# Query projection split into two 64-row PE tiles over two PSUM banks, and the row-max turn issued as a tiled matmul

A Trainium2 kernel in raw Bass, reviewed for correctness before it was run.

## The reference

~~~python
import numpy as np
import jax
import jax.numpy as jnp
def _softmax(x, axis=-1):
    return jax.nn.softmax(x, axis=axis)
def _gelu(x):
    return jax.nn.gelu(x, approximate=True)
def _silu(x):
    return jax.nn.silu(x)
def _sigmoid(x):
    return jax.nn.sigmoid(x)
def _layernorm(x, axis=-1, eps=1e-05):
    m = jnp.mean(x, axis=axis, keepdims=True)
    v = jnp.var(x, axis=axis, keepdims=True)
    return (x - m) / jnp.sqrt(v + eps)
def _scatter_add(tgt, idx, src, axis=0):
    return tgt.at[idx].add(src)
def _segment_sum(src, seg, n):
    return jax.ops.segment_sum(src, seg, n)
kernel_name = 'mk_macaron_d1_jaxref_r8_6863ba'
def setup_inputs(seed: int=0):
    np.random.seed(seed)
    _w = jnp.asarray
    def _L0_attn_setup():
        import jax, jax.numpy as jnp
        import numpy as np
        D_MODEL, H, DK, DV = (128, 16, 64, 64)
        key = jax.random.key(seed)
        ks = jax.random.split(key, 9)
        s = lambda fan_in: 1.0 / np.sqrt(fan_in)
        return {'x': jax.random.normal(ks[0], (2, 256, D_MODEL), dtype=jnp.float32), 'Wq': jax.random.uniform(ks[1], (D_MODEL, H * DK), jnp.float32, -s(D_MODEL), s(D_MODEL)), 'bq': jax.random.uniform(ks[2], (H * DK,), jnp.float32, -s(D_MODEL), s(D_MODEL)), 'Wk': jax.random.uniform(ks[3], (D_MODEL, DK), jnp.float32, -s(D_MODEL), s(D_MODEL)), 'bk': jax.random.uniform(ks[4], (DK,), jnp.float32, -s(D_MODEL), s(D_MODEL)), 'Wv': jax.random.uniform(ks[5], (D_MODEL, DV), jnp.float32, -s(D_MODEL), s(D_MODEL)), 'bv': jax.random.uniform(ks[6], (DV,), jnp.float32, -s(D_MODEL), s(D_MODEL)), 'Wo': jax.random.uniform(ks[7], (H * DV, D_MODEL), jnp.float32, -s(H * DV), s(H * DV)), 'bo': jax.random.uniform(ks[8], (D_MODEL,), jnp.float32, -s(H * DV), s(H * DV))}
    _L0_attn_in = _L0_attn_setup()
    def _L0_ffn_setup():
        import jax, jax.numpy as jnp
        import numpy as np
        K = 2
        key = jax.random.key(seed)
        ks = jax.random.split(key, 9)
        B, S, D, O, E = (4, 128, 128, 128, 8)
        sc = 0.02
        return {'x': jax.random.normal(ks[0], (B, S, D), dtype=jnp.float32), 'gate_w': jax.random.normal(ks[1], (D, E), dtype=jnp.float32) * sc, 'gate_b': jax.random.normal(ks[2], (E,), dtype=jnp.float32) * sc, 'w1': jax.random.normal(ks[3], (E, D, O), dtype=jnp.float32) * sc, 'b1': jax.random.normal(ks[4], (E, O), dtype=jnp.float32) * sc, 'w2': jax.random.normal(ks[5], (E, O, O), dtype=jnp.float32) * sc, 'b2': jax.random.normal(ks[6], (E, O), dtype=jnp.float32) * sc, 'w3': jax.random.normal(ks[7], (E, O, O), dtype=jnp.float32) * sc, 'b3': jax.random.normal(ks[8], (E, O), dtype=jnp.float32) * sc}
    _L0_ffn_in = _L0_ffn_setup()
    _d = {'L0_attn_x': _L0_attn_in['x'], 'L0_attn_Wq': _L0_attn_in['Wq'], 'L0_attn_bq': _L0_attn_in['bq'], 'L0_attn_Wk': _L0_attn_in['Wk'], 'L0_attn_bk': _L0_attn_in['bk'], 'L0_attn_Wv': _L0_attn_in['Wv'], 'L0_attn_bv': _L0_attn_in['bv'], 'L0_attn_Wo': _L0_attn_in['Wo'], 'L0_attn_bo': _L0_attn_in['bo'], 'L0_ffn_gate_w': _L0_ffn_in['gate_w'], 'L0_ffn_gate_b': _L0_ffn_in['gate_b'], 'L0_ffn_w1': _L0_ffn_in['w1'], 'L0_ffn_b1': _L0_ffn_in['b1'], 'L0_ffn_w2': _L0_ffn_in['w2'], 'L0_ffn_b2': _L0_ffn_in['b2'], 'L0_ffn_w3': _L0_ffn_in['w3'], 'L0_ffn_b3': _L0_ffn_in['b3']}
    _x0 = _d['L0_attn_x']
    _d['L0_attn_x'] = jax.random.normal(jax.random.fold_in(jax.random.key(seed), 1), (8, 512, 128), dtype=_x0.dtype)
    del _x0
    return _d
def reference(L0_attn_x, L0_attn_Wq, L0_attn_bq, L0_attn_Wk, L0_attn_bk, L0_attn_Wv, L0_attn_bv, L0_attn_Wo, L0_attn_bo, L0_ffn_gate_w, L0_ffn_gate_b, L0_ffn_w1, L0_ffn_b1, L0_ffn_w2, L0_ffn_b2, L0_ffn_w3, L0_ffn_b3):
    def _L0_attn_ref(x, Wq, bq, Wk, bk, Wv, bv, Wo, bo):
        import jax, jax.numpy as jnp
        import numpy as np
        D_MODEL, H, DK, DV = (128, 16, 64, 64)
        B, S, _ = x.shape
        q = (x @ Wq + bq).reshape(B, S, H, DK)
        k = x @ Wk + bk
        v = x @ Wv + bv
        scores = jnp.einsum('bshd,btd->bhst', q, k) / np.sqrt(DK).astype(x.dtype)
        w = jax.nn.softmax(scores, axis=-1)
        out = jnp.einsum('bhst,btd->bshd', w, v).reshape(B, S, H * DV)
        return out @ Wo + bo
    def _L0_ffn_ref(x, gate_w, gate_b, w1, b1, w2, b2, w3, b3):
        import jax, jax.numpy as jnp
        import numpy as np
        K = 2
        E = gate_w.shape[-1]
        logits = jnp.einsum('bsd,de->bse', x, gate_w) + gate_b
        probs = jax.nn.softmax(logits, axis=1)
        vals, idx = jax.lax.top_k(probs, K)
        h = jax.nn.relu(jnp.einsum('bsd,edo->ebso', x, w1) + b1[:, None, None, :])
        h = jax.nn.relu(jnp.einsum('ebso,eop->ebsp', h, w2) + b2[:, None, None, :])
        y = jax.nn.relu(jnp.einsum('ebso,eop->ebsp', h, w3) + b3[:, None, None, :])
        onehot = jax.nn.one_hot(idx, E, dtype=x.dtype)
        w_tok = jnp.einsum('bske,bsk->bse', onehot, vals)
        ind = onehot.max(axis=2)
        v = jnp.einsum('ebso,bse->eo', y, w_tok)
        out = jnp.einsum('bse,eo->bso', ind, v)
        return out
    x = L0_attn_x
    x = x + 0.5 * _L0_ffn_ref(_layernorm(x, axis=-1), L0_ffn_gate_w, L0_ffn_gate_b, L0_ffn_w1, L0_ffn_b1, L0_ffn_w2, L0_ffn_b2, L0_ffn_w3, L0_ffn_b3)
    x = x + _L0_attn_ref(_layernorm(x, axis=-1), L0_attn_Wq, L0_attn_bq, L0_attn_Wk, L0_attn_bk, L0_attn_Wv, L0_attn_bv, L0_attn_Wo, L0_attn_bo)
    x = x + 0.5 * _L0_ffn_ref(_layernorm(x, axis=-1), L0_ffn_gate_w, L0_ffn_gate_b, L0_ffn_w1, L0_ffn_b1, L0_ffn_w2, L0_ffn_b2, L0_ffn_w3, L0_ffn_b3)
    return x
_drawn_inputs = setup_inputs
def setup_inputs(seed=0):
    import zlib
    import numpy as np
    out = dict(_drawn_inputs(seed))
    spreads = {}
    factors = {'L0_attn_Wq': 4.941,
     'L0_attn_bq': 8.0,
     'L0_attn_Wk': 5.005,
     'L0_attn_bk': 64.0,
     'L0_attn_Wv': 2.986,
     'L0_attn_bo': 9.178,
     'L0_ffn_gate_b': 64.0,
     'L0_ffn_w1': 8.0,
     'L0_ffn_b1': 8.0,
     'L0_ffn_w2': 8.0,
     'L0_ffn_b2': 8.0,
     'L0_ffn_w3': 4.378,
     'L0_attn_bv': 4.343}
    for name, (base, spread) in spreads.items():
        noise = np.random.default_rng([zlib.crc32(name.encode()), seed]).standard_normal(out[name].shape)
        drawn = base * np.exp(spread * noise) if base else spread * noise
        out[name] = jnp.asarray(drawn.astype(out[name].dtype))
    for name, factor in factors.items():
        out[name] = (out[name] * factor).astype(out[name].dtype)
    return out
~~~

## The kernel before

This version passed the check below.

Parts that the change does not touch are left out, as marked.

~~~python
from contextlib import ExitStack
import concourse.bass as bass
from concourse import mybir
F32 = mybir.dt.float32
F32R = mybir.dt.float32r
ALU = mybir.AluOpType
ACT = mybir.ActivationFunctionType
AX = mybir.AxisListType
P = 128
EPS = 1e-5
def wait(engine, semaphore, value):
    if isinstance(value, int) and value <= 0:
        return
    engine.wait_ge(semaphore, value)
def at(start, count=1):
    return slice(start, start + count) if isinstance(start, int) else bass.ds(start, count)
def macaron_kernel(nc, x, Wq, bq, Wk, bk, Wv, bv, Wo, bo, gate_w, gate_b, w1, b1, w2, b2, w3, b3, out):
    B, S, D = x.shape
    E = gate_w.shape[1]
    DK = Wk.shape[1]
    H = Wq.shape[1] // DK
    TPB = S // P
    NT = B * TPB
    NCH = H * DK // P
    SLOT = 32
    GROUPS = B // TPB
    QUADS = H // TPB
    HPQ = H // QUADS
    PAIRS = HPQ // 2
    UNITS = PAIRS * TPB
    NQ = B * QUADS
    NU = B // 2 * E
    SCALE = float(DK) ** -0.5
    assert D == P and E == 8 and DK == 64 and TPB == 4 and HPQ == 4
    with ExitStack() as ctx:
        def sb(name, shape, dt=F32):
            return ctx.enter_context(nc.sbuf_tensor(name, shape, dt))
        def sem(name):
            return ctx.enter_context(nc.semaphore(name))
# ... lines 40 to 64 left out
        PU = sb("P_wb", [P, UNITS, 2, S])
# ... lines 66 to 73 left out
        US = sb("sum_picksT", [P, 2, PAIRS, 2, S])
# ... lines 75 to 77 left out
        VB = t2[:, 1, :].rearrange("p (j d) -> p j d", j=TPB)
# ... lines 79 to 85 left out
        wd = nc.dram_tensor("wd", [GROUPS, E, TPB, TPB, P], F32, kind="Internal").ap()
        brow = wb1[0:ROWS, 4, 0:P]
        R = sb("R", [P, 3 * E, S], F32R)
        QH, QL = (R[:, TPB * u:TPB * (u + 1), :].rearrange("p (g c) s -> p g c s", g=2) for u in range(2))
        XA = R[:, 2 * TPB:2 * TPB + 2, :]
        KH = R[:, 2 * TPB + 2:2 * TPB + 4, :]
        KL = R[:, 2 * TPB + 4:2 * TPB + 6, :]
        NEG = sb("NEG", [P, P], F32R)
# ... lines 94 to 97 left out
        OT = sb("OT_xnT", [P, NCH, S])
        OZ = sb("OZ", [P, 2, PAIRS, S])
        SZ = sb("SZ", [P, S])
        zrc = sb("zrc", [HPQ * 16, 2, S // 16])
        zc, rc = zrc[:, 0, :], zrc[:, 1, :]
        rzd = nc.dram_tensor("rzd", [2, 2, PAIRS, S], F32, kind="Internal").ap()
# ... lines 104 to 106 left out
        PT = picksT.rearrange("p u b t -> p (u b t)").rearrange("p (n s) -> p n s", s=S)
# ... lines 108 to 115 left out
        GW = (({"prs": lg0[:, :], "wT": turned_w(0)}, second_group),
              ({"lgs": lg0[:, :], "prs": lg0[:, :], "wT": wTs[:, :]}, second_group))
        exT = yT
        MR = sb("MR", [P, 2, PAIRS, S], F32R)
# ... lines 120 to 126 left out
        def pair(name):
            return ctx.enter_context(nc.psum_tensor(name, [P, 2, 512], F32))
# ... lines 129 to 156 left out
        F = [ffn_sems(0), ffn_sems(1)]
# ... lines 158 to 179 left out
        def ring_table():
            uses, drained_by = {}, []
            def use(name, *drains):
                assert name not in uses
                uses[name] = len(drained_by)
                drained_by.append(drains)
            def slot(name):
                return (uses[name] + 1) % len(ring)
            def wait_drained(engine, name):
                if uses[name] >= len(ring):
                    for semaphore, value in drained_by[uses[name] - len(ring)]:
                        engine.wait_ge(semaphore, value)
            return use, slot, wait_drained
        use0, slot0, wait_drained0 = ring_table()
        use, slot, wait_drained = ring_table()
        def order(g):
            todo = []
# ... lines 197 to 215 left out
        EARLY = {(NQ - 9, 0): [("turn", 0)], (NQ - 9, 1): [("logits", 0), ("turn", 1)], (NQ - 8, 0): [("logits", 1), ("turn", 2)],
                 (NQ - 8, 1): [("logits", 2), ("turn", 3)], (NQ - 7, 0): [("logits", 3)], (NQ - 4, 0): [("probs", 0)],
                 (NQ - 3, 0): [("picks", 0)]}
        EARLY_NORMALS = {NQ - 10: (0,), NQ - 9: (1, 2), NQ - 8: (3,)}
        MOMENTS4 = NQ - 12
        PROBS0, CHOICE0 = NQ - 7, NQ - 4
        EARLY_DRAINS = {"logits": lambda b: (F[1]["lgs_rows"], b + 1), "turn": lambda b: (s_ex, b + 1),
# ... lines 223 to 240 left out
        MISC_DRAINS = {"x_turn": lambda b: (s_xtd, b + 1), "k": lambda b: (s_kl, b + 1),
# ... lines 242 to 283 left out
        TAIL = {0: [("reciprocals", NQ - 1), ("turn", 2), ("normal", 3)],
# ... lines 285 to 325 left out
        UNIT_USES = {"layer1": lambda f, u: [(F[f]["h1_ready"], u + 1)], "layer2": lambda f, u: [(F[f]["relu2_done"], 2 * u + 2)],
# ... lines 327 to 359 left out
        PARTS = [slice(0, 2 * TPB), slice(2 * TPB, NT // 2), slice(NT // 2, NT), slice(0, TPB), slice(TPB, 3 * TPB), slice(3 * TPB, NT), slice(0, NT // 2),
                 slice(NT // 2, NT - TPB), slice(NT - TPB, NT)]
        @block.sync
        def _(sp):
# ... lines 364 to 381 left out
            for c in range(2):
                sp.dma_start(wks[:, DK * c:DK * (c + 1)], Wk).then_inc(s_wa, 16)
            sp.dma_start(wvs[:, :], Wv).then_inc(s_wa, 16)
            sp.dma_start(bvb[:, :], bv.partition_broadcast(P)).then_inc(s_wa, 16)
            def load_wb(f, p, e):
                half = slice(2 * (p % 2), 2 * (p % 2) + 2)
                sp.dma_start(PU[:, e, :, :].rearrange("p h s -> p (h s)"), wd[p // 2, e, half, :, :]
                             .rearrange("o j p -> (o j p)").partition_broadcast(P)).then_inc(s_wb[e], 16)
# ... lines 390 to 393 left out
            def later_weights(f):
                s = F[f]
                for p in range(1, B // 2):
                    for e in range(E):
                        sp.wait_ge(s["l3_drained"], E * (p - 1) + e + 1)
                        if p == GROUPS and e == 0:
                            send_weights(f, 1, GW[f][1]["wT"])
                            sp.wait_ge(s["wd_written"], 16 * 2)
# ... lines 402 to 408 left out
            def late_weights():
                sp.wait_ge(F[1]["wd_written"], 16)
                def first(e):
                    sp.wait_ge(s_pv, UNITS * (NQ - 1) + e + 1)
                    sp.wait_ge(s_ua, (TPB - 1) * (PAIRS * (NQ - 1) + e // TPB) + max(e % TPB, 1))
                    load_wb(1, 0, e)
                first(0)
                first(1)
                spread_sums(NQ - 1)
                first(2)
                first(3)
                send_reciprocals(NQ - 1)
                for e in range(TPB, E):
                    first(e)
                later_weights(1)
            def place_half(c):
                wait(sp, s_mt, c + 1)
                for par in range(2):
                    sp.dma_start(MR[DK * par:DK * par + 1, 0, c, :].rearrange("o (j s) -> o j s", j=TPB).bitcast(F32),
                                 mT[TPB * par:TPB * (par + 1), :].bitcast(F32)).then_inc(s_mrow, 16)
            def place_max_row(g):
                wait(sp, s_mt, g + 2)
                for par in range(2):
                    sp.dma_start(MR[DK * par:DK * par + 1, g % 2, :, :].rearrange("o c (j s) -> o (c j) s", j=TPB).bitcast(F32),
                                 mT[UNITS * par:UNITS * (par + 1), :].bitcast(F32)).then_inc(s_mrow, 16)
            def spread_sums(g):
                wait(sp, s_sz, g + 1)
# ... lines 436 to 439 left out
            def send_reciprocals(g):
# ... lines 441 to 443 left out
                wait(sp, s_sc, g - 1)
                for par in range(2):
                    sp.dma_start(rzb[DK * par:DK * (par + 1), g % 2, :, :], rzd[g % 2, par].partition_broadcast(DK)
                                 ).then_inc(s_rzb, 16)
            def attention():
# ... lines 449 to 468 left out
        def _(pool):
            pool.memset(ident[:, :], 0.0).then_inc(s_id0, 1)
            pool.wait_ge(s_id0, 1)
            pool.affine_select(out=ident[:, :], in_=ident[:, :], compare_op=ALU.not_equal, fill=1.0, base=0,
                               pattern=[[-1, P]], channel_multiplier=1).then_inc(s_id, 1)
            def add_exp(g, c):
                for t in range(1, TPB):
                    pool.wait_ge(s_exp, UNITS * g + TPB * c + t + 1)
                    if t == 1:
                        wait(pool, s_sf, g - 1)
                        first = PU[:, TPB * c, :, :]
                    else:
                        pool.wait_ge(s_ua, (TPB - 1) * (PAIRS * g + c) + t - 1)
                        first = US[:, g % 2, c, :, :]
                    pool.tensor_tensor(US[:, g % 2, c, :, :], first, PU[:, TPB * c + t, :, :], ALU.add).then_inc(s_ua, 1)
            def xa_low(b):
                pool.wait_ge(s_xtd, b + 1)
                pool.tensor_tensor(XA[:, 1, :], xaT, XA[:, 0, :].bitcast(F32), ALU.subtract).then_inc(s_xal, 1)
            def weight_low(k):
                pool.wait_ge(s_wh, k + 1)
                hi, lo = (wqhi[:, :], wqlo[:, :]) if k == 3 else (
                    t[:, k, :, :].rearrange("p e o -> p (e o)") for t in (whi, wlo))
                pool.tensor_tensor(lo, wraw[k], hi.bitcast(F32), ALU.subtract).then_inc(s_wl, 1)
# ... lines 492 to 495 left out
            def minus_ones():
                pool.memset(NEG[:, :].bitcast(F32), 0.0).then_inc(s_neg, 1)
                for par in range(2):
                    pool.wait_ge(s_neg, par + 1)
                    pool.memset(NEG[DK * par:DK * par + 1, :].bitcast(F32), -1.0).then_inc(s_neg, 1)
                pool.wait_ge(s_neg, 3)
            def head():
# ... lines 503 to 527 left out
            def attention():
# ... lines 529 to 533 left out
                for g in range(NQ):
                    for c in range(PAIRS):
                        add_exp(g, c)
                    if g % QUADS == 1 and g // QUADS + 1 < B:
                        xa_low(g // QUADS + 1)
            minus_ones()
            head()
# ... lines 541 to 545 left out
        def _(pe):
            def warm(bank, count):
                for _ in range(count):
                    pe.transpose(bank[:, 0:P], ident[:, :], ident[:, :])
            pe.wait_ge(s_id, 1)
            warm(turned_bank(2), 36)
            pe.wait_ge(s_rows, 16 * 7)
            pe.transpose(head_pair("rows")[:, 0, 0:ROWS], brow[:, :], ident[0:ROWS, 0:ROWS]).then_inc(s_bt, 1)
            def product(pair, layer, e, high, low, low_ready=None):
                for k in range(2):
                    pe.matmul(pair[:, k, :], whi[:, layer, e, :], high[:, k, :], start=True, stop=False)
                for k in range(2):
                    pe.matmul(pair[:, k, :], wlo[:, layer, e, :], high[:, k, :], start=False, stop=False)
                for k in range(2):
                    if low_ready is not None:
                        pe.wait_ge(*low_ready(k))
                    mm = pe.matmul(pair[:, k, :], whi[:, layer, e, :], low[:, k, :], start=False, stop=True)
                return mm
            def layer1(f, u):
                s, p, e = F[f], u // E, u % E
# ... lines 566 to 584 left out
            def last_layer3(f, u):
# ... lines 586 to 588 left out
                for k in range(2):
                    pe.wait_ge(s["h2_high"], 2 * u + k + 1)
                    pe.matmul(pair[:, k, :], whi[:, 2, e, :], h2h[:, k, :], start=True, stop=False)
                    pe.matmul(pair[:, k, :], wlo[:, 2, e, :], h2h[:, k, :], start=False, stop=False)
                    pe.wait_ge(s["h2_ready"], 2 * u + k + 1)
                    pe.matmul(pair[:, k, :], whi[:, 2, e, :], h2l[:, k, :], start=False, stop=True).then_inc(s["l3_done"], 1)
            def turn_x(f, b, bank):
                s = F[f]
                pe.wait_ge(s["xn_done"], b + 1)
                turn(bank, lambda k: xn[:, b % 2, k, :]).then_inc(s["xn_transposed"], 1)
            def logits(f, b, bank):
                s, q = F[f], b % TPB
                pe.wait_ge(s["xnT_ready"], b + 1 - 2 * f)
                pe.matmul(bank[SLOT * q:SLOT * (q + 1), :], gws[:, :], xnT(f, b), start=True, stop=True).then_inc(s["logits_done"], 1)
            def turn_probs(f, g, bank):
                s = F[f]
                pe.wait_ge(s["probs_ready"], g + 1)
                turn(bank, lambda k: GW[f][g]["prs"][:, P * k:P * (k + 1)]).then_inc(s["probs_transposed"], 1)
            def turn_weights(f, g, bank):
                s = F[f]
                pe.wait_ge(s["wtk_ready"], g + 1)
                pe.transpose(bank, wtk[:, g, :, :].rearrange("p e t -> p (e t)"), ident[:, :]).then_inc(s["picks_transposed"], 1)
            def turn_indicators(bank):
                for g in range(GROUPS):
                    mm = pe.transpose(bank[:, P * g:P * (g + 1)], ind[:, TPB * TPB * g:TPB * TPB * (g + 1), :].rearrange("p t e -> p (t e)"),
                                      ident[:, :])
                return mm
            def head():
                warm(turned_bank(2), 8)
# ... lines 618 to 627 left out
                for e in range(E):
                    mm = pe.matmul(head_pair("rows")[:, 1, e:e + 1], wraw[1][:, P * e:P * (e + 1)], bcol[:, R_B1 + e:R_B1 + e + 1],
                                   start=True, stop=True)
                mm.then_inc(s_b2m, 1)
                layer1(0, 0)
                wait_drained0(pe, ("turn_probs", 0))
# ... lines 634 to 639 left out
            def turn(bank, columns):
                for k in range(TPB):
                    mm = pe.transpose(bank[:, P * k:P * (k + 1)], columns(k), ident[:, :])
                return mm
            def early_gate(g, n):
                s = F[1]
                wait_drained(pe, ("gate", g, n))
                for kind, b in EARLY[g, n]:
                    bank = early_bank(g, n, kind)
                    if kind == "logits":
                        pe.wait_ge(s_ex, b + 1)
                        pe.matmul(bank[SLOT * b:SLOT * (b + 1), :], gws[:, :], exT, start=True, stop=True).then_inc(s["logits_done"], 1)
                    elif kind == "turn":
                        pe.wait_ge(s_en, b + 1)
# ... lines 654 to 659 left out
            def first_turns():
                s = F[1]
                wait_drained(pe, "first_turns")
                for b in range(2):
                    pe.wait_ge(s["xn_done"], b + 1)
                    turn(ring[slot("first_turns")][:, b, :], lambda k: xn[:, b, k, :]).then_inc(s["xn_transposed"], 1)
            def units(f):
                s = F[f]
                for stage, arg in unit_steps(f):
# ... lines 669 to 674 left out
                    elif stage in UNIT_USES:
# ... lines 676 to 685 left out
                        elif stage == "y_back":
                            y_back(arg, bank, SZ[:, :])
                        elif stage == "turn_probs":
                            turn_probs(f, arg, bank)
                        elif stage == "picks":
                            turn_weights(f, arg, bank[:, 0:P])
                            turn_indicators(bank[:, P:3 * P]).then_inc(s["picks_transposed"], 1)
                            pe.matmul(other[:, 0:NT * E], ones[:, :], wtk[:, :, :, :].rearrange("p g e t -> p (g e t)"),
                                      start=True, stop=True).then_inc(s["picks_transposed"], 1)
            def update(f):
                s = F[f]
                warm(expert_pair(f, 2, NU - 1)[:, 0, :], 24)
                pe.wait_ge(s["v_ready"], 1)
                pe.transpose(psX[0][:, 0:P], vrep[:, :, :].rearrange("p t e -> p (t e)"), ident[:, :]).then_inc(s["v_transposed"], 1)
                pe.wait_ge(s["VB_ready"], 1)
                for b in range(B - 2 if f == 0 else B):
                    apply_update(f, b)
            def apply_update(f, b):
                s = F[f]
                bank = update_banks[b % len(update_banks)]
                if f == 0 and b >= len(update_banks):
                    pe.wait_ge(s["x_updated"], 1)
                    wait(pe, s_uc, b - len(update_banks))
                elif f == 1:
                    wait(pe, s["x_updated"], b + 1 - len(update_banks))
                if b == 0:
                    pe.wait_ge(s["ind_taken"], 1)
                rows = slice(SLOT * (b % TPB), SLOT * (b % TPB + 1))
                pe.matmul(bank[:, :], indT[rows, b // TPB, :], VB[rows].rearrange("p j d -> p (j d)"), start=True, stop=True,
                          tile_position=(rows.start, 0)).then_inc(s["update_done"], 1)
            def x_turn(b, bank):
                pe.wait_ge(s_axn, b + 1)
                for j in range(TPB):
                    mm = pe.transpose(bank[:, P * j:P * (j + 1)], xn[:, 0, j, :], ident[:, :])
                mm.then_inc(s_xt, 1)
            def k_proj(b, bank):
                pe.wait_ge(s_xtd, b + 1)
                pe.matmul(bank, wks[:, :], xaT, start=True, stop=True).then_inc(s_kf, 1)
            def v_proj(b, bank):
                for j in range(TPB):
                    mm = pe.matmul(bank[:, DK * j:DK * (j + 1)], xaT[:, P * j:P * (j + 1)], wvs[:, :], start=True, stop=True)
                mm.then_inc(s_vf, 1)
            def q_proj(g):
                wait_drained(pe, ("q", g))
                pe.wait_ge(s_xal, g // QUADS + 1)
                for c in range(PAIRS):
                    bank = ring[slot(("q", g))][:, c, :]
                    cols = slice(P * (PAIRS * (g % QUADS) + c), P * (PAIRS * (g % QUADS) + c + 1))
                    pe.matmul(bank, wqhi[:, cols], XA[:, 0, :], start=True, stop=False)
                    pe.matmul(bank, wqhi[:, cols], XA[:, 1, :], start=False, stop=False)
                    pe.matmul(bank, wqlo[:, cols], XA[:, 0, :], start=False, stop=True).then_inc(s_qf, 1)
            def halves(of, u):
                return of[0:DK, u], of[DK:2 * DK, u]
            def scores_for_max(g, u):
                c, j = u // TPB, u % TPB
                wait_drained(pe, ("max", g, u))
                if j == 0:
                    pe.wait_ge(s_qh, PAIRS * g + c + 1)
                if u == 0:
                    pe.wait_ge(s_kh, g // QUADS + 1)
                banks = ring[slot(("max", g, u))]
                for par in range(2):
                    rows = slice(DK * par, DK * (par + 1))
                    mm = pe.matmul(banks[:, par, :], QH[rows, g % 2, c, P * j:P * (j + 1)], KH[rows, g // QUADS % 2, :],
                                   start=True, stop=True)
                mm.then_inc(s_s, 1)
            def scores(g, u):
                c, t = u // TPB, u % TPB
                wait_drained(pe, ("scores", g, u))
                if t == 0:
                    pe.wait_ge(s_ql, PAIRS * g + c + 1)
                if u == 0:
                    pe.wait_ge(s_kl, g // QUADS + 1)
                if t == 0:
                    pe.wait_ge(s_mrow, 32 * (g + 2) if g else 32 * (c + 1))
                banks = ring[slot(("scores", g, u))]
                kv, keys = g // QUADS % 2, slice(P * t, P * (t + 1))
                upper, lower = (slice(DK * par, DK * (par + 1)) for par in range(2))
                both = ((0, upper), (1, lower))
                for par, rows in both:
                    pe.matmul(banks[:, par, :], KH[rows, kv, keys], QH[rows, g % 2, c, :], start=True, stop=False)
                for par, rows in both:
                    pe.matmul(banks[:, par, :], KH[rows, kv, keys], QL[rows, g % 2, c, :], start=False, stop=False)
                for par, rows in both:
                    pe.matmul(banks[:, par, :], KL[rows, kv, keys], QH[rows, g % 2, c, :], start=False, stop=False)
                for par, rows in both:
                    mm = pe.matmul(banks[:, par, :], NEG[rows, :], MR[rows, g % 2, c, :], start=False, stop=True)
                mm.then_inc(s_st, 1)
            def sums(g, bank):
                pe.wait_ge(s_ua, (TPB - 1) * PAIRS * (g + 1))
                for par in range(2):
                    for c in range(PAIRS):
                        row = SLOT * (PAIRS * par + c)
                        mm = pe.matmul(bank[row:row + SLOT, :], ones[:, 0:SLOT], US[:, g % 2, c, par, :], start=True, stop=True,
                                       tile_position=(0, row))
                mm.then_inc(s_sf, 1)
            def turn_max(g, bank):
                pe.wait_ge(s_max, UNITS * (g + 1))
                pe.transpose(bank[0:2 * UNITS, 0:P], mx[:, :, :].rearrange("p h u -> p (h u)"), ident[:, :]).then_inc(s_mf, 1)
            def turn_half(c):
                wait_drained(pe, ("half", c))
                pe.wait_ge(s_max, TPB * (c + 1))
                pe.transpose(ring[slot(("half", c))][0:2 * TPB, 1, 0:P], mx0[:, c, :, :].rearrange("p h j -> p (h j)"), ident[:, :]
                             ).then_inc(s_mf, 1)
            def weigh(g, c, t):
                if t == 0:
                    pe.wait_ge(s_v, g // QUADS + 1)
                pe.wait_ge(s_exp, UNITS * g + TPB * c + t + 1)
                for row in range(0, P, SLOT):
                    par, d = row // DK, row % DK
                    mm = pe.matmul(ring[slot(("weigh", g))][row:row + SLOT, c, :], Vn[:, g // QUADS % 2, t, d:d + SLOT],
                                   PU[:, TPB * c + t, par, :], start=(t == 0), stop=(t == TPB - 1), tile_position=(0, row))
                mm.then_inc(s_pv, 1)
            def out_proj(b, bank):
                if b == 0:
                    pe.wait_ge(s_wo, 16)
                pe.wait_ge(s_sc, QUADS * (b + 1))
                for c in range(NCH):
                    mm = pe.matmul(bank, wos[:, c, :], OT[:, c, :], start=(c == 0), stop=(c == NCH - 1))
                mm.then_inc(s_op, 1)
            def y_back(b, bank, turned=yT):
                pe.wait_ge(s_yb, b + 1)
                for j in range(TPB):
                    mm = pe.transpose(bank[:, P * j:P * (j + 1)], turned[:, P * j:P * (j + 1)], ident[:, :])
                mm.then_inc(s_yt, 1)
            def attention():
                pe.wait_ge(s_wa, 16 * 4)
                apply_update(0, B - 2)
                apply_update(0, B - 1)
                warm(psX[1], 16)
                x_turn(0, psX[1])
                k_proj(0, psX[0])
                v_proj(0, psX[1])
                pe.wait_ge(s_wl, 4)
                pe.wait_ge(s_uc, 3)
                pe.wait_ge(s_uc, B - 1)
                pe.wait_ge(s_kl, 1)
                pe.wait_ge(s_v, 1)
                for what, g, u in first_order():
                    if what == "q":
                        q_proj(g)
                    elif what == "half":
                        turn_half(u)
                    else:
                        scores_for_max(g, u)
                for g in range(NQ):
                    b, i = g // QUADS, g % QUADS
                    for what, of, u in quad_order(g):
                        if what == "half":
# ... lines 835 to 837 left out
                        else:
                            scores(of, u)
                    for step in full_steps(g):
                        if step == "q":
                            q_proj(g + 2)
                            if i == 2 and b + 1 < B:
                                v_proj(b + 1, misc_bank(g, "v"))
                        elif step == "turn":
                            wait_drained(pe, ("turn", g))
                            banks = ring[slot(("turn", g))]
                            if g + 1 < NQ:
                                turn_max(g + 1, banks[:, 1, :])
                            if g:
                                sums(g - 1, banks[:, 0, :])
                        elif step in ("gate0", "gate1"):
                            early_gate(g, int(step[-1]))
                        elif step == "first_turns":
                            first_turns()
                        elif step == "out":
                            wait_drained(pe, ("out", g))
                            out_proj(b - 1, ring[slot(("out", g))][:, 0, :])
                        elif step == "weigh":
                            wait_drained(pe, ("weigh", g))
                            for c in range(PAIRS):
                                for t in range(TPB):
                                    weigh(g, c, t)
                        else:
                            wait_drained(pe, ("misc", g))
                            if i == 2:
                                k_proj(b + 1, misc_bank(g, "k"))
                            if i == 1 and b + 1 < B:
                                x_turn(b + 1, misc_bank(g, "x_turn"))
                            if i == 3:
# ... lines 871 to 878 left out
        def _(act):
# ... lines 880 to 900 left out
            def weight_high(k):
                act.wait_ge(s_w[k], 16)
                act.copy(wqhi[:, :] if k == 3 else whi[:, k, :, :].rearrange("p e o -> p (e o)"), wraw[k]).then_inc(s_wh, 1)
            def exp_again():
                act.activation(gst[:, 1, 3:4], epsb[:, 0:1], ACT.Exp, scale=-1.0)
# ... lines 906 to 917 left out
            def head():
# ... lines 919 to 922 left out
                for c in range(2):
                    act.dma_start(brow[R_BK:R_BK + 1, DK * c:DK * (c + 1)], bk.rearrange("(c p) -> c p", p=DK)).then_inc(s_rows, 16)
                root(0)
                act.wait_ge(s_bt, 1)
                act.copy(bcol[:, :], head_pair("rows")[:, 0, 0:ROWS]).then_inc(s_bc, 1)
                root(1)
                exp_again()
# ... lines 930 to 957 left out
            def logit_rows(f, b, bank):
                s, rows = F[f], slice(SLOT * (b % TPB), SLOT * (b % TPB + 1))
                act.wait_ge(s["logits_done"], b + 1)
                act.activation(GW[f][b // TPB]["lgs"][rows, :], bank[rows, :], ACT.Identity, bias=gbc[rows, 0:1]).then_inc(s["lgs_rows"], 1)
            def gate_exp(f, g):
                s = F[f]
# ... lines 964 to 1034 left out
            def x_turned(b, bank):
                act.wait_ge(s_xt, b + 1)
                act.copy(XA[:, 0, :], bank)
                act.copy(xaT, bank).then_inc(s_xtd, 1)
            def k_high(b, bank):
                act.wait_ge(s_kf, b + 1)
                act.activation(KH[:, b % 2, :], bank, ACT.Identity, bias=bcol[:, R_BK:R_BK + 1]).then_inc(s_kh, 1)
            def q_high(g):
                for c in range(PAIRS):
                    act.wait_ge(s_qf, PAIRS * g + c + 1)
                    k = R_BQ + PAIRS * (g % QUADS) + c
                    act.activation(QH[:, g % 2, c, :], ring[slot(("q", g))][:, c, :], ACT.Identity, bias=bcol[:, k:k + 1]
                                   ).then_inc(s_qh, 1)
            def exponent(g, u):
                act.wait_ge(s_st, UNITS * g + u + 1)
                if g:
                    act.wait_ge(s_pv, UNITS * (g - 1) + u + 1)
                    act.wait_ge(s_ua, (TPB - 1) * (PAIRS * (g - 1) + u // TPB) + max(u % TPB, 1))
                elif u == UNITS // 2:
                    act.wait_ge(s_u, B - 1)
                act.activation(PU[:, u, :, :], ring[slot(("scores", g, u))][:, :, :], ACT.Exp, scale=SCALE).then_inc(s_exp, 1)
            def take_sums(g, bank):
                act.wait_ge(s_sf, g + 1)
                wait(act, s_zc, 16 * HPQ * g)
                act.copy(SZ[:, :], bank).then_inc(s_sz, 1)
            def take_pair(g, c):
                act.wait_ge(s_pv, UNITS * g + TPB * (c + 1))
                wait(act, s_sc, g - 1)
                act.copy(OZ[:, g % 2, c, :], ring[slot(("weigh", g))][:, c, :]).then_inc(s_oz, 1)
            def y_bias(b, bank, turned=yT):
                act.wait_ge(s_op, b + 1)
# ... lines 1066 to 1071 left out
            def attention():
# ... lines 1073 to 1088 left out
                for g in range(NQ):
                    b, i = g // QUADS, g % QUADS
                    for u in range(UNITS):
                        exponent(g, u)
                    if i == 2 and b + 1 < B:
                        k_high(b + 1, misc_bank(g, "k"))
                    if g + 2 < NQ:
                        q_high(g + 2)
                    if i == 1 and b + 1 < B:
                        x_turned(b + 1, misc_bank(g, "x_turn"))
                    if projects(g):
                        y_bias(b - 1, ring[slot(("out", g))][:, 0, :])
                    early_gate(g, 0)
                    if g == NQ - 1:
                        for b2 in range(2):
                            act.wait_ge(F[1]["xn_transposed"], b2 + 1)
                            act.copy(xh[:, b2, :], ring[slot("first_turns")][:, b2, :]).then_inc(F[1]["x_high"], 1)
                    if g:
                        take_sums(g - 1, ring[slot(("turn", g))][:, 0, :])
                    if g == NQ - 1:
                        root(7)
                    if i == 0 and b + 1 < B:
                        attention_normal(b + 1)
                    take_pair(g, 0)
# ... lines 1113 to 1134 left out
        def _(dve):
# ... lines 1136 to 1177 left out
            def unpadded(bank):
                return bank.rearrange("p (t e) -> p t e", e=SLOT)[:, :, 0:E]
            def by_batch(tiles):
                return tiles.rearrange("p (b j) e -> p j b e", b=TPB)
            def by_expert(weights):
                return weights.rearrange("p e (b j) -> p j b e", b=TPB)
            def by_column(tiles):
                return tiles.rearrange("p (j b) e -> p j b e", j=TPB)
            def head():
# ... lines 1187 to 1202 left out
                dve.wait_ge(s_id, 1)
                dve.tensor_reduce(mask[:, :], ident[:, :].rearrange("p (b j e) -> p j b e", b=TPB, j=TPB), AX.XY, ALU.add).then_inc(s_mask, 1)
                dve.wait_ge(s["logits_done"], TPB)
                dve.wait_ge(s_gb, 16 * (1 + TPB))
# ... lines 1207 to 1244 left out
            def largest(f, g):
                s = F[f]
                dve.wait_ge(s["lgs_rows"], rows_count(f, TPB * g + TPB - 1))
                dve.tensor_reduce(gst[:, g, 0:1], GW[f][g]["lgs"], AX.X, ALU.max, negate=True).then_inc(s["largest"], 1)
            def inverted_sum(f, g):
                s = F[f]
                dve.wait_ge(s["gate_exp"], g + 1)
                dve.reciprocal(gst[:, g, 2:3], gst[:, g, 1:2]).then_inc(s["sum_inverted"], 1)
            def choose_first(f, banks):
                s, n = F[f], TPB * TPB
                ta, tb, oh2 = (banks[:, 1, n * E * k:n * E * (k + 1)].rearrange("p (t e) -> p t e", e=E) for k in range(3))
# ... lines 1256 to 1271 left out
            def first_of_equals(ta, out):
# ... lines 1273 to 1275 left out
                choice_link(dve.tensor_tensor(out, ta, tms.unsqueeze(2).to_broadcast([P, n, E]), ALU.is_equal))
            def choose_late(f, part, bank):
                s, (pt, ta, tb, oh1) = F[f], GW[f][1]["small"]
                t = slice(TPB * TPB, 2 * TPB * TPB)
# ... lines 1280 to 1329 left out
            def update(f):
# ... lines 1331 to 1336 left out
                dve.scalar_tensor_tensor(out=vrep, in0=vv[:, :].unsqueeze(1).to_broadcast(tiles), scalar=0.5,
                                         in1=hv[:, :].unsqueeze(1).to_broadcast(tiles), op0=ALU.mult, op1=ALU.add).then_inc(s["v_ready"], 1)
                dve.wait_ge(s["v_transposed"], 1)
                dve.wait_ge(s_mask, 1)
# ... lines 1341 to 1351 left out
            def v_bias(b, bank):
                dve.wait_ge(s_vf, b + 1)
                dve.tensor_tensor(Vn[:, b % 2], bank[:, 0:TPB * DK].rearrange("p (j d) -> p j d", j=TPB),
                                  bvb[:, :].unsqueeze(1).to_broadcast([P, TPB, DK]), ALU.add).then_inc(s_v, 1)
            def q_low(g):
                for c in range(PAIRS):
# ... lines 1358 to 1362 left out
            def row_max(g, u):
                dve.wait_ge(s_s, UNITS * g + u + 1)
                dve.tensor_reduce(mx[:, :, u] if g else mx0[:, u // TPB, :, u % TPB], ring[slot(("max", g, u))][:, :, :], AX.X, ALU.max).then_inc(s_max, 1)
            def half_turned(c):
                dve.wait_ge(s_mf, c + 1)
                wait(dve, s_mrow, 32 * c)
                dve.tensor_copy(mT[0:2 * TPB, :], ring[slot(("half", c))][0:2 * TPB, 1, 0:P]).then_inc(s_mt, 1)
            def max_turned(g, bank):
                dve.wait_ge(s_mf, g + 2)
                wait(dve, s_mrow, 32 * (g + 1))
                dve.tensor_copy(mT[0:2 * UNITS, :], bank[0:2 * UNITS, 0:P]).then_inc(s_mt, 1)
            def reciprocals(g):
                dve.wait_ge(s_zc, 16 * HPQ * (g + 1))
                wait(dve, s_rzd, 16 * g)
                dve.reciprocal(rc, zc).then_inc(s_rc, 1)
            def scale(g):
# ... lines 1379 to 1381 left out
                if i == 0:
                    wait(dve, s_op, g // QUADS)
                dve.tensor_tensor(OT[:, PAIRS * i:PAIRS * (i + 1), :], OZ[:, g % 2, :, :], rzb[:, g % 2, :, :], ALU.mult
                                  ).then_inc(s_sc, 1)
# ... lines 1386 to 1476 left out
_INS = ["L0_attn_x", "L0_attn_Wq", "L0_attn_bq", "L0_attn_Wk", "L0_attn_bk", "L0_attn_Wv", "L0_attn_bv", "L0_attn_Wo",
        "L0_attn_bo", "L0_ffn_gate_w", "L0_ffn_gate_b", "L0_ffn_w1", "L0_ffn_b1", "L0_ffn_w2", "L0_ffn_b2", "L0_ffn_w3",
        "L0_ffn_b3"]
def kernel(**inputs):
# ... lines 1481 to 1486 left out
    for name in _INS:
        a = _np.ascontiguousarray(inputs[name])
        arrays[f"in_{name}"] = a
        args.append(nc.dram_tensor(f"in_{name}", a.shape, _mybir.dt.from_np(a.dtype), kind="ExternalInput").ap())
    shape = inputs["L0_attn_x"].shape
    args.append(nc.dram_tensor("out_0", shape, _mybir.dt.float32, kind="ExternalOutput").ap())
# ... lines 1493 to 1496 left out
~~~

## The change

The query projection now runs in the same 64-row tiling that the score matmuls use. Each 128-deep product becomes an upper and a lower half, crossed over the two banks so that the halves run side by side while filling different banks. The term that needs the low part of the activations goes last. The turn of the row maxima becomes a matmul against the identity at tile position (0, 0), so that it shares the column tiling of the `sums` matmuls that follow it.

~~~diff
--- before.py
+++ after.py
@@ -727,14 +727,21 @@
                 mm.then_inc(s_vf, 1)
             def q_proj(g):
                 wait_drained(pe, ("q", g))
                 pe.wait_ge(s_xal, g // QUADS + 1)
-                for c in range(PAIRS):
-                    bank = ring[slot(("q", g))][:, c, :]
-                    cols = slice(P * (PAIRS * (g % QUADS) + c), P * (PAIRS * (g % QUADS) + c + 1))
-                    pe.matmul(bank, wqhi[:, cols], XA[:, 0, :], start=True, stop=False)
-                    pe.matmul(bank, wqhi[:, cols], XA[:, 1, :], start=False, stop=False)
-                    pe.matmul(bank, wqlo[:, cols], XA[:, 0, :], start=False, stop=True).then_inc(s_qf, 1)
+                banks = ring[slot(("q", g))]
+                first = P * PAIRS * (g % QUADS)
+                upper, lower = (slice(DK * par, DK * (par + 1)) for par in range(2))
+                terms = ((wqhi, 0), (wqlo, 0), (wqhi, 1))
+                for n, (weights, part) in enumerate(terms):
+                    if part == 1:
+                        pe.wait_ge(s_xal, g // QUADS + 1)
+                    for step, tiles in enumerate((((upper, 0), (lower, 1)), ((lower, 0), (upper, 1)))):
+                        for rows, c in tiles:
+                            mm = pe.matmul(banks[:, c, :], weights[rows, first + P * c:first + P * (c + 1)], XA[rows, part, :],
+                                           start=(n == 0 and step == 0), stop=(n == 2 and step == 1))
+                            if n == 2 and step == 1:
+                                mm.then_inc(s_qf, 1)
             def halves(of, u):
                 return of[0:DK, u], of[DK:2 * DK, u]
             def scores_for_max(g, u):
                 c, j = u // TPB, u % TPB
@@ -780,9 +787,10 @@
                                        tile_position=(0, row))
                 mm.then_inc(s_sf, 1)
             def turn_max(g, bank):
                 pe.wait_ge(s_max, UNITS * (g + 1))
-                pe.transpose(bank[0:2 * UNITS, 0:P], mx[:, :, :].rearrange("p h u -> p (h u)"), ident[:, :]).then_inc(s_mf, 1)
+                pe.matmul(bank[0:2 * UNITS, 0:P], mx[:, :, :].rearrange("p h u -> p (h u)"), ident[:, :], start=True, stop=True,
+                          tile_position=(0, 0)).then_inc(s_mf, 1)
             def turn_half(c):
                 wait_drained(pe, ("half", c))
                 pe.wait_ge(s_max, TPB * (c + 1))
                 pe.transpose(ring[slot(("half", c))][0:2 * TPB, 1, 0:P], mx0[:, c, :, :].rearrange("p h j -> p (h j)"), ident[:, :]
~~~

## The check

The check is the build for the chip, then a run in the instruction-level simulator with its race detector on. The run must end, and the outputs must be finite and agree with the reference within bounds. The ways it can end:

A. it passes
B. a data race: two accesses to the same memory (SBUF, PSUM or DRAM) that nothing orders, a PSUM bank conflict among them
C. a semaphore race: a wait that different increments can meet, or an increment or clear that is not ordered with a wait and can change what the wait sees
D. deadlock or hang: instructions wait on each other for ever, whether the build finds the cycle, the simulator stops, or the run times out
E. NaN or inf turns up in an output or on the way
F. wrong values: finite, but they differ from the reference by more than the check allows
G. a read of memory that was never written or still holds another tile's data, or an access out of bounds
H. the build refuses the kernel: no space, an operand or instruction that the hardware rules do not allow, or a check of the builder such as low-precision accumulation
I. the chip stops the program with an error

## The review, before the run

**Algebra of `q_proj`.** `terms` holds (wqhi, XA0), (wqlo, XA0) and (wqhi, XA1), the same three products as before. For each term and each c, both `upper` and `lower` are issued once, so the full 128-row contraction is covered. `first + P * c` equals the old column start. Only the fp32 summation order changes.

**Accumulation flags.** Step 0 of term 0 issues (upper, 0) and (lower, 1) with `start=True`, one start per bank. (lower, 0) and (upper, 1) then add. Each output spans all 128 partitions and 512 columns, so the start clears exactly its own bank. The last write to each bank carries `stop`.

**`s_qf`.** The increment sits under `n == 2 and step == 1`, over two tiles, which gives 2 = `PAIRS` per quad as before. The first increment is on (lower, 0), the last write to bank 0. The second is on (upper, 1), the last write to bank 1. `q_high` waits for `PAIRS * g + c + 1`, which matches that order. PE completes in program order, and `scores` already relies on this with one `s_st` increment for both row tiles.

**XA reuse.** ACT runs `q_high(g + 2)` before `x_turned(b + 1)`, so both `s_qf` increments of the batch's last projection arrive before XA[:, 0] is overwritten. `xa_low` follows through `s_xtd`. The front wait on `s_xal` stays, so the inner one is redundant and cannot block. `attention` waits for `s_wl` to reach 4, which covers `wqlo`.

**Operands.** A 64-row F32R stationary of 128 columns, a 512-column moving operand, and starts at 0 and 64 are the shapes that `scores` already builds. Both operands share their start partition.

**Least trusted place: two row tiles into one bank.** In `scores`, each row tile keeps its own bank. Here (upper, 0) and (lower, 0) both write bank 0 with no semaphore between them. The Trainium skill's PSUM page says that different row tiles may not access one bank at the same time, and that software must prevent it.

- Let T be the streaming time, with a start skew of about 4 ns. (upper, 0) streams over 0..T and (lower, 1) over 4..T+4.
- (lower, 0) needs the lower rows, so it starts no earlier than T+4, after (upper, 0) has streamed.
- (upper, 1) is queued behind it and starts near T+8, after (lower, 1).
- At the next term, (upper, 0) waits for (upper, 1) to leave the upper rows, and by then (lower, 0) is done. (lower, 1) is queued behind that.

The crossed order therefore keeps the two tiles in different banks at every moment, using equal lengths and in-order issue. What remains is a detector that treats row tiles as unordered streams and ignores this argument.

**`turn_max`.** `mx` read as [128, 16] against `ident` gives `mx` transposed, in [16, 128]. `UNITS * (g + 1)` waits for every column of `mx`, and the call is only for quads from 1 on, so no unwritten column can put NaN into the contraction. Both operands are fp32 and so is PSUM. The bank is `banks[:, 1, :]`, while `sums` uses `banks[:, 0, :]`; `wait_drained(pe, ("turn", g))` covers both. `s_mf` still rises by one. A 16-column output at position (0, 0) must be accepted as a 32-column tile, a small build risk. `sums` already uses explicit positions with 32 columns.

**Numerics.** The maximum is only a shift, shared by numerator and sum, so rounding in the turn cancels. The query changes by fp32 rounding only. A top-2 flip in the second gate would need a near-exact tie among a token's probabilities, which is unlikely.

**Deadlock.** No wait is added that was not already satisfied, and no increment is lost.

Chances: A 62%, B 24%, C 1%, D 1%, E 1%, F 4%, G 1%, H 5%, I 1%.

Forecast: A

## The result

The version failed with a data race.

~~~text
PsumBankConflict: PSUM bank conflict (core 0): PE WRITE(ring1) and the earlier PE WRITE(ring1) both use PSUM bank 2, partitions 0-31, and nothing orders them: the earlier instruction is PE instruction #761 and engine PE is only synchronized with PE instructions through #760. PSUM collision: two Tensor Engine matmuls from different row tiles (stationary operands at SBUF partitions 0 and 64, tiling mode 64x128) write the same PSUM bank quadrant (partitions 0-127 and 0-127) without ordering. The PE array runs different row tiles of one tiling mode concurrently; on trn2 this is NRT error 1004 (PSUM_COLLISION) at 4 or more fp32 columns per matmul and silently wrong sums at 1-2 columns. Order the two with a semaphore wait, or put them on different banks. (neuron-cc's scheduler fences such pairs, in a pass concourse does not run; Tile serializes the accesses to each PSUM bank.)
Prior Instruction I-2854 :  PE Matmult wait:S[xa_low]>=1 out=[dt.float32@ring1_set:[[1024, 128], [1, 512]]] in=[dt.float32r@R_set+4096:[[12288, 64], [1, 512]], dt.float32r@wqhi_set:[[1024, 64], [1, 128]]] start_tensor_calc=True stop_tensor_calc=False tile_size=(64, 128) tile_position=(0, 0) 
Current Instruction I-2856 :  PE Matmult out=[dt.float32@ring1_set:[[1024, 128], [1, 512]]] in=[dt.float32r@R_set+790528:[[12288, 64], [1, 512]], dt.float32r@wqhi_set+65536:[[1024, 64], [1, 128]]] start_tensor_calc=False stop_tensor_calc=False tile_size=(64, 128) tile_position=(64, 0) 
~~~

## Why

**Where it fails.** The two instructions in the message can be counted out of the new `q_proj`.

- I-2854 waits for `xa_low` at 1 and reads `wqhi_set` from element 0, so `g // QUADS` is 0 and `first` is 0. That makes it quad g = 0, reached from the `first_order()` loop.
- `XA` starts at `R[:, 8, :]`, which is 8 × 512 = 4096 elements into a row of 24 × 512 = 12288. I-2854's moving operand `R_set+4096` is therefore `XA[0:64, 0, :]`. With `start_tensor_calc=True`, this is tile (upper, 0) of term 0, step 0.
- I-2856 reads `R_set+790528`, and 64 × 12288 + 4096 = 790528, so it is `XA[64:128, 0, :]`. Its weights start at 65536 = 64 × 1024, which is row 64 of `wqhi`, columns 0–127. With start False, this is tile (lower, 0) of term 0, step 1.
- By code order, the one instruction between them is (lower, 1), which goes to the other bank.

**The fault.** The tuple `(((upper, 0), (lower, 1)), ((lower, 0), (upper, 1)))` sends both row tiles into `banks[:, 0, :]`, and likewise into `banks[:, 1, :]`. The outputs are 128 partitions by 512 columns, so every quadrant of the bank is shared. One tile sits at `tile_position=(0, 0)` and the other at `(64, 0)`. The array may run such tiles concurrently, so program order on PE does not count as order between their writes.

No wait separates them. The only wait inside the loop is `pe.wait_ge(s_xal, g // QUADS + 1)` before the third term. It waits on Pool's increment, repeats a value already reached at the front of `q_proj`, and says nothing about earlier matmuls. Hence "engine PE is only synchronized with PE instructions through #760", while the earlier writer is #761.

**Why neighbouring code passes.** `scores` and `scores_for_max` also use 64-row tiles, but write `banks[:, par, :]`, so each row tile keeps its own bank. The old `q_proj` used all 128 rows in one instruction, so there were no row tiles to order. Both are in the version that passed.

**Repair.** None is shown. The smallest that the evidence supports is to restore the old loop over c with full-height operands in `q_proj`. That removes the second row tile, so it cures the fault (not run in combination with the new `turn_max`).

To keep the tiling, run all three terms of (upper, 0) and (lower, 1) first. Put an increment on the last of these matmuls and make PE wait for it, then run all three terms of (lower, 0) and (upper, 1). That leaves one ordered crossing per quad, as the tool's "Order the two with a semaphore wait" asks (not run).

**Not involved.** The start and stop flags, the two `s_qf` increments, the order of the terms and the new `turn_max` have no part in this report.

**Not settled.** The report names only the first pair. The crossing in bank 1 and those between later terms have the same shape, but no message covers them. `turn_max` comes later in PE's program than this stop, so its tiled form was not run here.

## On a chip

It may fail there too: the Trainium skill's page "PSUM — Partial Sum Buffer" reports that two TensorE writes from different row tiles of one mode into one bank and quadrant raise error 1004 at four or more fp32 columns, and these have 512. Whether this crossed issue order would keep the writes apart in time on silicon is not shown by anything here, and the code contains nothing that guarantees it.

## The review in hindsight

The review found the place and the mechanism, called it the least trusted, and gave B 24%, yet forecast A. The step that went wrong is "The crossed order therefore keeps the two tiles in different banks at every moment, using equal lengths and in-order issue."

That let a timing estimate stand in for an ordering. Its margin is about 4 ns. It assumes that upper and lower tiles take equally long from streaming to the PSUM write, which was not checked. The crossing goes both ways, upper then lower and later lower then upper, so a difference in latency would eat into the margin in one direction.

The review had itself just written that software must prevent such access, and that there is "no semaphore between them". It then named "a detector that treats row tiles as unordered streams and ignores this argument" as the remaining risk but rated it well below a pass, although the check includes a race detector and counts PSUM bank conflicts as races.

The comparison it drew with `scores` was also decisive: `banks[:, par, :]` there ties the bank to the row tile, while the new tuple pairs each bank with both. That contrast, with no wait in the loop on an increment from the earlier matmuls, was enough to answer B before any run. The checks of algebra, flags and `s_qf` counts hold against the code; the run stopped too early to test them.

## What to carry to other kernels

When a full-height matmul is split into row tiles, list the pair (row tile, PSUM bank) for each instruction. If two row tiles of one tiling mode write the same bank and quadrant, there must be a semaphore wait between them from which the earlier matmul's completion follows, or an explicit drain, or they need separate banks. Program order on PE, and the in-order completion that makes one increment on the last matmul sound, do not order those writes against each other. An argument from stream lengths and issue skew is not an ordering, and the race detector here did not accept it.
